# A change to a kernel

A Trainium2 kernel in raw Bass. Each change is traced through the code before it is run; then its result is given, and at the end why.

## The inputs

The reference program's inputs, by name, type and shape:

~~~text
x: float32 [16, 256, 256]
ctx_512: float32 [16, 256, 128]
L0_attn_Wq: float32 [256, 256]
L0_attn_Wk: float32 [256, 256]
L0_attn_Wv: float32 [256, 256]
L0_attn_lambda_params: float32 [4]
L0_attn_g1: float32 [256]
L0_attn_g2: float32 [16]
L0_attn_g3: float32 [256]
L0_attn_W1: float32 [256, 256]
L0_attn_W2: float32 [256, 256]
L0_xattn_Wq: float32 [256, 256]
L0_xattn_bq: float32 [256]
L0_xattn_Wk: float32 [128, 256]
L0_xattn_bk: float32 [256]
L0_xattn_Wv: float32 [128, 256]
L0_xattn_bv: float32 [256]
L0_ffn_wi: float32 [1024, 256]
L0_ffn_bi: float32 [1024]
L0_ffn_wo: float32 [256, 1024]
L0_ffn_bo: float32 [256]
L0_ffn_lora_A: float32 [8, 16, 256]
L0_ffn_lora_B: float32 [8, 1024, 16]
L0_ffn_gate_w: float32 [8, 256]
L0_ffn_gate_b: float32 [8]
~~~

## The kernel

This version passes the check below. Parts that the changes do not touch are left out, as marked.

~~~python
from contextlib import ExitStack
import numpy as np
import concourse.bass as bass
from concourse import mybir
F32 = mybir.dt.float32
F32R = mybir.dt.float32r
BF16 = mybir.dt.bfloat16
ALU = mybir.AluOpType
ACT = mybir.ActivationFunctionType
AX_X = mybir.AxisListType.X
P = 128
UNITS = 16
T = 256
TT = T // P
SU = UNITS // 2
ST = 2 * TT
SW = ST * P
D = 256
KD = D // P
H, HD = 16, 16
# ... lines 21 to 23 left out
SETS = 2
PG = P // (TG * SETS)
ROUNDS = 2
GR = PG // ROUNDS
# ... lines 28 to 30 left out
FT = FF // P
# ... lines 32 to 37 left out
class Unit:
    def __init__(self, pair, offset, least):
        self.pair, self.offset = pair, offset
        self.index = 2 * pair + offset
        self.slot = offset % 2
        self.turn = pair + offset // 2
        self.least = least
    def has(self, back):
        return self.least >= back
    def before(self, back):
        return Unit(self.pair, self.offset - back, self.least - back)
def nth(u, per_unit, k, loops=0):
    return u.index * per_unit + (k + loops * UNITS * per_unit)
def landed(u, dmas=1, loops=0):
    return u.turn * (16 * dmas) + 16 * dmas + loops * SLOT_FULL * dmas
def over_units(eng, units, stages):
    last = max(lag for lag, _ in stages)
    deepest = 4 if last <= 2 else 6
    assert last + 2 <= deepest and units % 2 == 0
    def step(t, pair=None):
        for lag, emit in stages:
            if pair is not None:
                emit(Unit(pair, t - lag, deepest - lag))
            elif 0 <= t - lag < units:
                emit(Unit(0, t - lag, t - lag))
    for t in range(deepest):
        step(t)
    with eng.Fori(deepest // 2, units // 2) as pair:
        for t in range(2):
            step(t, pair)
    for t in range(units, units + last):
        step(t)
def decoder(nc, x, ctx_512, Wq, Wk, Wv, lam, g1, g2, g3, W1, W2,
            xWq, xbq, xWk, xbk, xWv, xbv, wi, bi, wo, bo, lora_A, lora_B, gate_w, gate_b, out):
    assert x.shape == (UNITS, T, D)
    with ExitStack() as ctx:
# ... lines 74 to 76 left out
        def sem(name):
            assert name not in names
            names.add(name)
            return ctx.enter_context(nc.semaphore(name))
        pairs = [ctx.enter_context(nc.psum_tensor(f"banks{i}", [P, 2, 512], F32)) for i in range(4)]
        bank = [pairs[i // 2][:, i % 2] for i in range(8)]
# ... lines 83 to 97 left out
        g2row = sb("g2row", [P, H, HD])
# ... lines 99 to 101 left out
        bic = sb("bic", [P, FT])
# ... lines 103 to 113 left out
        qk_d = nc.dram_tensor("qk_scratch", (SU, ST, 2 * KD, HD, H // 2, P), F32).ap()
        v_d = nc.dram_tensor("v_scratch", (SU, SETS * TG, D, ST * PG), F32).ap()
# ... lines 116 to 127 left out
        with ExitStack() as a:
# ... lines 129 to 143 left out
            g2raw = sb("g2raw", [P, H, HD], F32, a)
# ... lines 145 to 165 left out
        with ExitStack() as a:
            below("project", PROJECT, a)
            xin = sb("xin", [P, 2, ST, D], F32, a)
            p_st = sb("p_st", [P, 2, ST, 6], F32, a)
            p_mv = sb("p_mv", [P, 2, ST, 2], F32, a)
            p_ve = sb("p_ve", [P, 2, ST], F32, a)
            p_rs = sb("p_rs", [P, 2, ST], F32, a)
            p_xn = sb("p_xn", [P, 2, ST, D], F32, a)
            p_xT = [pair(f"p_xT{i}", [P, KD, SW], a) for i in range(2)]
            p_exp = sb("p_exp", [P, 2, 512], F32, a)
            p_elu = sb("p_elu", [P, 2, 512], F32, a)
            p_qk = sb("p_qk", [P, 2, 2 * KD, SW], F32, a)
            p_v = sb("p_v", [P, 2, KD, SW], F32, a)
        p_in = [sem(f"p_in{i}") for i in range(2)]
        p_stats, p_var, p_ved, p_rstd = sem("p_stats"), sem("p_var"), sem("p_var_eps"), sem("p_rstd")
        p_norm, p_turned, p_hi, p_lo = sem("p_norm"), sem("p_turned"), sem("p_hi"), sem("p_lo")
        p_qkd, p_vd, p_negd, p_expd = sem("p_qkd"), sem("p_vd"), sem("p_negd"), sem("p_expd")
        p_elud, p_fin, p_vcopy = sem("p_elud"), sem("p_fin"), sem("p_vcopy")
        p_stored = [sem(f"p_stored{i}") for i in range(2)]
        s_mask = sem("masks_made")
        with ExitStack() as a:
            h_qk = sb("h_qk", [P, 2, 2 * H, P], F32, a)
            h_v = sb("h_v", [P, 2, HD, ST * PG], F32, a)
# ... lines 189 to 195 stand in the diff
        with ExitStack() as a:
            below("mix", MIX, a)
            m_w = sb("m_w", [P, 2, TT, D], F32, a)
            m_x = sb("m_x", [P, 2, TT, D], F32, a)
            m_sq = sb("m_sq", [P, TT, D], F32, a)
            m_ss = sb("m_ss", [P, TT * H], F32, a)
            m_ms = sb("m_ms", [P, 2, TT * H], F32, a)
            m_rh = sb("m_rh", [P, 2, TT * H], F32, a)
            m_n1 = sb("m_n1", [P, TT, D], F32, a)
            m_at = sb("m_at", [P, TT, D], F32, a)
            m_s3 = sb("m_s3", [P, TT], F32, a)
            m_m3 = sb("m_m3", [P, TT], F32, a)
            m_r3 = sb("m_r3", [P, TT], F32, a)
            m_t3 = sb("m_t3", [P, TT, D], F32, a)
            m_a2 = sb("m_a2", [P, 2, TT, D], F32, a)
# ... lines 211 to 215 left out
            brow = sb("brow", [P, D], F32, a)
# ... lines 217 to 224 left out
        with ExitStack() as a:
            borow = sb("borow", [P, D], F32, a)
            nbic = sb("nbic", [P, FT], F32, a)
# ... lines 228 to 276 left out
            f_xb = sb("f_xb", [P, 2, TT, D], F32, a)
            f_hT = pair("f_hT", [P, FT, T], a)
        c_xin = [sem(f"c_xin{i}") for i in range(2)]
        c_cin = [sem(f"c_cin{i}") for i in range(2)]
        c_stats, c_var, c_ved, c_rstd, c_nmrd, c_norm = (sem(n) for n in ("c_stats", "c_var", "c_var_eps", "c_rstd", "c_mean_rstd", "c_norm"))
        c_turned, c_hi, c_lo = sem("c_turned"), sem("c_hi"), sem("c_lo")
        c_xbd, c_rrd, c_rd = sem("c_xbd"), sem("c_rrd"), sem("c_rd")
        c_cturned, c_chi, c_clo = sem("c_cturned"), sem("c_chi"), sem("c_clo")
        c_cnhi, c_cnlo = sem("c_cnhi"), sem("c_cnlo")
        c_u, c_uhi, c_ulo = sem("c_u"), sem("c_uhi"), sem("c_ulo")
        c_s, c_mxd, c_mrd, c_nbd, c_pd, c_invd = sem("c_s"), sem("c_mxd"), sem("c_mrd"), sem("c_nbd"), sem("c_pd"), sem("c_invd")
        c_pturned, c_phi, c_plo = sem("c_pturned"), sem("c_phi"), sem("c_plo")
        c_o, c_ohi, c_olo = sem("c_o"), sem("c_ohi"), sem("c_olo")
        c_f, c_yd = sem("c_f"), sem("c_yd")
        f_stats, f_var, f_ved, f_rstd, f_nmrd, f_norm = (sem(n) for n in ("f_stats", "f_var", "f_var_eps", "f_rstd", "f_mean_rstd", "f_norm"))
        f_turned, f_hi, f_lo = sem("f_turned"), sem("f_hi"), sem("f_lo")
# ... lines 293 to 299 stand in the diff
        f_yd = sem("f_yd")
        def blocks(key, rows, k):
            return [nat[key][:, m, k * P:(k + 1) * P] for m in rows]
        jobs = []
        for k in range(KD):
            jobs.append((blocks("q", (0, 1), k) + blocks("k", (0, 1), k), wqkvT, ("heads", k), k))
        for k in range(KD):
            jobs.append((blocks("v", (0, 1), k), wqkvT, (k, 512, 768), k))
        for key, dst in (("w1", w1T), ("w2", w2T)):
            jobs.append((blocks(key, (0, 1), 0) + blocks(key, (0, 1), 1), dst, None, None))
        EARLY = len(jobs)
        QKV = 2 * KD
        for k in range(KD):
            for half in range(2):
                jobs.append((blocks("wi", range(4 * half, 4 * half + 4), k), wiT, (k, 512 * half, 512 * half + 512), None))
        for j in range(0, FT, 2):
# ... lines 316 to 321 left out
        def target(part, at):
            if at is None:
                return part[:, :, :].rearrange("p a b -> p (a b)")
            if at[0] == "heads":
                return part[:, at[1], 0:512].rearrange("p (c e h) -> p c h e", c=4, e=HD)
            if at[0] == "rows":
                return part[:, at[1]:at[1] + 2, :].rearrange("p a b -> p (a b)")
            if at[0] == "flat":
                return part[:, at[1]:at[1] + 512]
            return part[:, at[0], at[1]:at[2]]
        def from_bank(b, blks, at):
            turned = b[:, 0:len(blks) * P]
            if at is not None and at[0] == "heads":
                return turned.rearrange("p (c h e) -> p c h e", c=4, e=HD)
            return turned
        N_QKV, N_EARLY, N_SMALL, N_LATE, N_ROWS = 3, 5, 4, 4, 4
        f_chain = sem("f_chain")
        s_passed = sem("waits_passed")
        def apart(eng):
# ... lines 341 to 355 stand in the diff
            def first_two(load):
                for n in range(2):
                    load(Unit(0, n, n))
            def but_first_two(load):
                return lambda u: None if isinstance(u.index, int) and u.index < 2 else load(u)
            def with_last(emit, units=UNITS):
                return lambda u: emit() if isinstance(u.index, int) and u.index == units - 1 else None
            def load_x(u):
                if u.has(2):
                    sp.wait_ge(p_norm, nth(u, 1, -1))
                    apart(sp)
                sp.dma_start(xin[:, u.slot], x_s[u.index]).then_inc(p_in[u.slot], 16)
            loads = [(nat[k], w.rearrange("(m p) f -> p m f", p=P)) for k, w in
                     (("q", Wq), ("k", Wk), ("v", Wv), ("w1", W1), ("w2", W2), ("xq", xWq), ("xk", xWk), ("xv", xWv))]
            sp.dma_start(g1c[:, :], g1.rearrange("(k p) -> p k", p=P), allow_slow_non_contiguous=True).then_inc(s_w["g1"], 16)
            for n, (dst, src) in enumerate(loads):
# ... lines 372 to 380 left out
            small = [
                     (lamt[:, :], lam.rearrange("(a n) -> a n", a=1).broadcast_to([P, 4])),
                     (g2raw[:, 0, :], g2.rearrange("(a n) -> a n", a=1).broadcast_to([P, HD])),
# ... lines 384 to 389 left out
            rows = [
                     (g3row[:, :], g3.rearrange("(a n) -> a n", a=1).broadcast_to([P, D])),
                     (bvrow[:, :], xbv.rearrange("(a n) -> a n", a=1).broadcast_to([P, D])),
                     (gbrow[:, :], gate_b.rearrange("(a n) -> a n", a=1).broadcast_to([P, EX])),
                     (bic[:, :], bi.rearrange("(k p) -> p k", p=P))]
            for dst, src in rows:
                sp.dma_start(dst, src, allow_slow_non_contiguous=True).then_inc(s_w["rows"], 16)
            assert (len(loads), len(small), len(late)) == (N_QKV + N_EARLY, N_SMALL, N_LATE)
            assert len(rows) == N_ROWS
            def store_qkv(u):
                for c in range(2 * KD):
                    sp.wait_ge(p_fin, nth(u, 4, c + 1))
                    sp.dma_start(qk_d[u.index, :, c].rearrange("i e h t -> (e h) i t"),
                                 p_qk[:, u.slot, c].rearrange("p (i t) -> p i t", i=ST)).then_inc(p_stored[u.slot], 16)
                for b in range(KD):
                    sp.wait_ge(p_vcopy, nth(u, 2, b + 1))
# ... lines 406 to 420 stand in the diff
                for v in range(2):
                    if u.has(1):
                        sp.wait_ge(stored[v], nth(u, 16, 0))
                        apart(sp)
                    sp.dma_start(w_s[u.index, v], h_wn[:, u.slot, TT * v:TT * v + TT]).then_inc(stored[v], 16)
            def heads_of(n):
                def emit(u):
                    if not isinstance(u.index, int) or u.index != (1, SU - 1)[n]:
                        return
                    if n == 0:
                        sp.wait_ge(s_foldlo, 3)
                        sp.wait_ge(s_wlo, len(jobs))
                    load_qk(Unit(0, n, n))
                    load_v(Unit(0, n, n))
                return emit
            over_units(sp, SU, [(0, but_first_two(load_x)), (1, heads_of(1)), (2, store_qkv), (2, heads_of(0))])
            def load_w(u):
                if u.has(2):
                    sp.wait_ge(m_n1d, nth(u, 1, -1))
                    apart(sp)
                sp.wait_ge(stored[u.slot], landed(u))
                apart(sp)
                sp.dma_start(m_w[:, u.slot], tiles(w_d)[u.index]).then_inc(m_win[u.slot], 16)
            def start_mix():
                first_two(load_w)
            over_units(sp, SU, [(0, but_first_two(load_qk)), (0, but_first_two(load_v)), (2, with_last(start_mix, SU)), (4, store_w)])
            def load_mx(u):
                if u.has(2):
                    sp.wait_ge(m_xad, nth(u, 1, -1))
                apart(sp)
                sp.dma_start(m_x[:, u.slot], x_t[u.index]).then_inc(m_xin[u.slot], 16)
            def store_x1(u):
                sp.wait_ge(m_yd, nth(u, 1, 1))
                apart(sp)
                sp.dma_start(x1_t[u.index], m_y[:, u.slot]).then_inc(stored[u.slot], 16)
            def load_x1(u):
                if u.has(2):
                    sp.wait_ge(c_yd, nth(u, 2, -2))
                    apart(sp)
                sp.wait_ge(stored[u.slot], landed(u, 1, 1))
                apart(sp)
                sp.dma_start(c_x[:, u.slot], x1_t[u.index]).then_inc(c_xin[u.slot], 16)
            def load_context(u):
                if u.has(2):
                    sp.wait_ge(c_cnlo, nth(u, 1, -1))
                    apart(sp)
                    sp.wait_ge(c_cturned, nth(u, 1, -1))
                apart(sp)
                sp.dma_start(c_c[:, u.slot], ctx_t[u.index]).then_inc(c_cin[u.slot], 16)
# ... lines 470 to 473 left out
            over_units(sp, UNITS, [(0, but_first_two(load_w)), (2, load_mx), (2, with_last(start_tail)), (4, store_x1)])
            def store_out(u):
                sp.wait_ge(f_yd, nth(u, 2, 2))
                apart(sp)
                sp.dma_start(out_t[u.index], f_xb[:, u.slot]).then_inc(stored[u.slot], 16)
            over_units(sp, UNITS, [(0, but_first_two(load_x1)), (0, but_first_two(load_context)), (4, store_out)])
# ... lines 480 to 487 left out
        def _(pe):
# ... lines 489 to 525 left out
            def turn(dst, tile):
# ... lines 527 to 531 left out
            def turn_x(u):
# ... lines 533 to 535 left out
                for k in range(KD):
                    for i in range(ST):
# ... lines 538 to 550 left out
                                      lambda p: xT[p][:, k, :], k == 0, k == KD - 1)
                    ins.then_inc(p_qkd, 1)
                return emit
            def project_v(b):
                def emit(u):
                    if u.has(1):
                        pe.wait_ge(p_vcopy, nth(u, 2, b - 1))
                    xT = p_xT[u.slot]
                    for k in range(KD):
                        ins = product(pe, bank[6 + b][:, :], lambda p: wqkvT[p][:, k, 512 + b * P:512 + (b + 1) * P],
                                      lambda p: xT[p][:, k, :], k == 0, k == KD - 1)
                    ins.then_inc(p_vd, 1)
                return emit
            over_units(pe, SU, [(2, project(0)), (2, project(1)), (1, turn_x), (2, project(2)), (2, project(3)), (2, project_v(0)), (2, project_v(1))])
            pe.wait_ge(p_elud, 4 * SU)
            pe.wait_ge(p_vcopy, 2 * SU)
# ... lines 567 to 573 stand in the diff
                        for c in range(SETS):
                            at = PG * c + GR * r + g
                            for i in range(ST):
                                rows = slice(32 * i, 32 * i + HD)
                                by_group = h_qk[rows, u.slot].rearrange("p (b h) (t g) -> p b g (h t)", b=2, t=TG)
                                ins = pe.matmul(bank[i][HT * c:HT * c + HT, g * HT:(g + 1) * HT],
                                                by_group[:, 1, at], by_group[:, 0, at], start=True, stop=True)
                    ins.then_inc(h_sd, 1)
                return emit
            def head_values(r):
                def emit(u):
                    if r == 0:
                        pe.wait_ge(h_vin[u.slot], landed(u, SETS))
                        if not u.has(1):
                            pe.wait_ge(h_zeroed, 1)
                    pe.wait_ge(h_smd, nth(u, 2 * ROUNDS, 2 * (r + 1)))
                    if r or u.has(1):
                        pe.wait_ge(h_wTd, nth(u, SETS * ROUNDS, SETS * r))
                    for g in range(GR):
                        for c in range(SETS):
                            for i in range(ST):
                                ins = pe.matmul(bank[4 + c][32 * i:32 * i + HD, g * HT:(g + 1) * HT],
# ... lines 596 to 600 left out
            def head_turn(q):
                def emit(u):
                    if q == 0:
                        pe.wait_ge(h_wTd, nth(u, SETS * ROUNDS, SETS * ROUNDS))
# ... lines 605 to 610 left out
            over_units(pe, SU, [(1, head_scores(0)), (2, head_values(1)), (3, head_turn(2)), (3, head_turn(3)),
                                (1, head_scores(1)), (1, head_values(0)), (2, head_turn(0)), (2, head_turn(1))])
            pe.wait_ge(h_wnd, 4 * SU)
# ... lines 614 to 619 left out
            ins.then_inc(s_brow, 1)
            def turn_attn(u):
# ... lines 622 to 624 left out
                turn(bank[u.slot], m_a2[:, u.slot]).then_inc(m_turned, 1)
# ... lines 626 to 645 left out
            over_units(pe, UNITS, [(4, hidden), (3, turn_attn), (4, mixed)])
            pe.wait_ge(m_yd, UNITS)
            def turn_cx(u):
                pe.wait_ge(c_norm, nth(u, 1, 1))
                pe.wait_ge(c_clo, nth(u, 1, 1))
                turn(bank[3], c_xn).then_inc(c_turned, 1)
            def turn_context(u):
                pe.wait_ge(c_cin[u.slot], landed(u))
# ... lines 654 to 674 left out
            def turn_p(u):
                pe.wait_ge(c_pd, nth(u, 2, 2))
                turn(bank[0], c_p).then_inc(c_pturned, 1)
# ... lines 678 to 692 left out
            def turn_f(u):
# ... lines 694 to 696 left out
                turn(bank[2], f_xn).then_inc(f_turned, 1)
# ... lines 698 to 721 left out
            def first(j):
                def emit(u):
# ... lines 724 to 726 left out
                    elif u.has(1):
# ... lines 728 to 764 left out
            over_units(pe, UNITS, [(4, fed(1)), (1, scores), (3, first(1)), (3, first(2)), (0, turn_context), (2, turn_f),
# ... lines 766 to 770 left out
        def _(act):
            act.wait_ge(s_w["g1"], 16)
            def high_parts(first, last):
                for n in range(first, last):
                    blks, dst, at, k = jobs[n]
                    act.wait_ge(s_turn, n + 1)
                    act.activation(target(dst[0], at), from_bank(bank[(n + 2) % 4], blks, at), ACT.Copy,
# ... lines 778 to 780 left out
            act.activation(flat(xqT[:, :, :]), bank[4][:, :], ACT.Copy).then_inc(s_foldc, 1)
            act.activation(flat(xkT[:, :, :]), bank[5][:, 0:2 * C], ACT.Copy).then_inc(s_foldc, 1)
# ... lines 783 to 786 left out
            act.activation(flat(mT[0][:, :, :]), bank[6][:, 0:2 * C], ACT.Copy).then_inc(s_folde, 1)
            act.activation(wbkrow[:, :], bank[7][:, 0:D], ACT.Copy).then_inc(s_folde, 1)
            act.activation(bqbk[:, :], bank[7][:, D:D + 1], ACT.Copy).then_inc(s_folde, 1)
            act.activation(bqk[:, :], bank[7][:, D + 8:D + 9], ACT.Copy).then_inc(s_folde, 1)
            act.activation(xwv[0][:, :], nat["xv"][:, 0, :], ACT.Copy).then_inc(s_folde, 1)
            high_parts(len(jobs) - 2, len(jobs))
            def p_split(u):
                if u.has(2):
                    act.wait_ge(p_vd, nth(u, 2, -2))
                for k in range(KD):
                    act.wait_ge(p_turned, nth(u, KD, k + 1))
                    act.activation(p_xT[u.slot][0][:, k, :], bank[k][:, :], ACT.Copy).then_inc(p_hi, 1)
            def p_exps(c):
                def emit(u):
                    act.wait_ge(p_qkd, nth(u, 4, c + 1))
                    if c >= 2 or u.has(1):
                        act.wait_ge(p_elud, nth(u, 4, c - 1))
                    act.activation(p_exp[:, c % 2], bank[2 + c][:, :], ACT.Relu, scale=-1.0).then_inc(p_negd, 1)
                    act.wait_ge(p_negd, nth(u, 4, c + 1))
                    act.activation(p_exp[:, c % 2], p_exp[:, c % 2], ACT.Exp, scale=-1.0).then_inc(p_expd, 1)
                return emit
            def p_values(b):
                def emit(u):
                    act.wait_ge(p_vd, nth(u, 2, b + 1))
                    if b == 0 and u.has(2):
                        act.wait_ge(p_stored[u.slot], u.turn * 96)
                    for c in range(SETS):
                        ins = act.activation(
                            p_v[:, u.slot, b, HT * TG * c:HT * TG * (c + 1)].rearrange("p (t i g) -> p t i g", t=TG, i=ST),
                            bank[6 + b][:, :].rearrange("p (i t s g) -> p s t i g", i=ST, t=TG, s=SETS)[:, c], ACT.Copy)
# ... lines 817 to 826 stand in the diff
                    if r == 0 and u.has(2):
                        act.wait_ge(h_td, nth(u, 4, -4))
                    to = h_wT[:, u.slot].rearrange("p h (t g) -> p (h t) g", t=TG)
                    for c in range(SETS):
                        act.activation(to[:, :, PG * c + GR * r:PG * c + GR * r + GR],
                                       bank[4 + c][:, :].rearrange("p (g x) -> p x g", g=GR), ACT.Copy).then_inc(h_wTd, 1)
                return emit
            def head_natural(q):
                def emit(u):
                    act.wait_ge(h_td, nth(u, 4, q + 1))
                    if q == 0 and u.has(2):
                        for v in range(2):
                            act.wait_ge(stored[v], nth(u, 16, -16))
                    to = h_wn[:, u.slot, :, 4 * q * HD:4 * (q + 1) * HD]
# ... lines 841 to 850 stand in the diff
                    act.wait_ge(m_ssd, nth(u, 1, 0))
                act.activation(flat(m_sq[:, :, :]), flat(m_w[:, u.slot]), ACT.Square).then_inc(m_sqd, 1)
            def m_squares3(u):
                act.wait_ge(m_atd, nth(u, 1, 1))
                if u.has(1):
                    act.wait_ge(m_m3d, nth(u, 1, 0))
                    act.wait_ge(m_t3d, nth(u, 2, 0))
                for i in range(TT):
                    act.activation(m_t3[:, i], m_at[:, i], ACT.Square, accum_out=m_s3[:, i:i + 1]).then_inc(m_s3d, 1)
            def m_split(u):
                act.wait_ge(m_turned, nth(u, 1, 1))
                if u.has(2):
                    act.wait_ge(m_h, nth(u, 1, -1))
                act.activation(flat(m_aT[u.slot][0][:, :, :]), bank[u.slot][:, :], ACT.Copy).then_inc(m_hi, 1)
            def m_gelus(u):
                act.wait_ge(m_h, nth(u, 1, 1))
# ... lines 867 to 872 left out
                act.activation(flat(m_hT[u.slot][0][:, :, :]), m_g[:, :], ACT.Copy).then_inc(m_ghi, 1)
            over_units(act, UNITS, [(4, m_gelus), (3, m_split), (2, m_squares3), (0, m_squares)])
# ... lines 875 to 884 left out
            def c_context(u):
# ... lines 886 to 888 left out
                act.activation(c_cT[0][:, :], bank[3][:, 0:T], ACT.Copy).then_inc(c_chi, 1)
# ... lines 890 to 894 left out
            def c_split(u):
# ... lines 896 to 898 left out
                act.activation(flat(c_xT[0][:, :, :]), bank[3][:, :], ACT.Copy).then_inc(c_hi, 1)
# ... lines 900 to 907 left out
            def c_psplit(u):
# ... lines 909 to 911 left out
                act.activation(flat(c_pT[0][:, :, :]), bank[0][:, :], ACT.Copy).then_inc(c_phi, 1)
            def c_osplit(u):
# ... lines 914 to 916 left out
                act.activation(c_oT[0][:, :], bank[2][:, 0:T], ACT.Copy).then_inc(c_ohi, 1)
# ... lines 918 to 921 left out
            def f_split(u):
# ... lines 923 to 925 left out
                act.activation(flat(f_xT[u.slot][0][:, :, :]), bank[2][:, :], ACT.Copy).then_inc(f_hi, 1)
            def f_adapters(u):
# ... lines 928 to 931 left out
                act.activation(f_lT[:, :], bank[1][:, 0:T], ACT.Copy).then_inc(f_lTd, 1)
                act.activation(f_a[:, :], bank[1][:, T:2 * T], ACT.Copy).then_inc(f_ad_, 1)
# ... lines 934 to 938 left out
            def f_adhigh(u):
# ... lines 940 to 942 left out
                act.activation(flat(f_adT[u.slot][0][:, :, :]), flat(f_ad[:, :, :]), ACT.Copy).then_inc(f_adhi, 1)
            HB = (6, 5, 4, 5)
            def relu(j):
                def emit(u):
                    act.wait_ge(f_base, nth(u, 4, j + 1))
                    if j >= 2 or u.has(1):
                        act.wait_ge(f_hsd, nth(u, 4, j - 1))
                    for c in range(2):
                        f = 2 * j + c
                        ins = act.activation(f_h1[:, j % 2, c * T:(c + 1) * T], bank[HB[j]][:, c * T:(c + 1) * T],
                                             ACT.Relu, bias=bic[:, f:f + 1])
                    ins.then_inc(f_h1d, 1)
                return emit
            def high(j):
                def emit(u):
                    act.wait_ge(f_hsd, nth(u, 4, j + 1))
                    if u.has(1):
                        act.wait_ge(f_fed, nth(u, 4, j - 3))
                    elif j == 0:
# ... lines 962 to 967 stand in the diff
                                    (1, c_exps), (2, f_split), (0, c_context), (3, relu(0)), (3, relu(1)), (1, c_psplit),
                                    (0, c_normalise), (2, f_adapters)])
        @block.vector
        def _(dve):
            dve.memset(mhalf[:, :], -0.5)
            dve.memset(nat["gw"][:, 0, :], 0.0).then_inc(s_gclear, 1)
            dve.memset(onesw[:, :], 1.0).then_inc(s_small, 1)
            dve.wait_ge(s_const, 1)
            dve.tensor_reduce(tokmask[:, :], identf[:, :].rearrange("p (j t) -> p t j", t=TG), AX_X, ALU.add).then_inc(s_mask, 1)
            dve.tensor_reduce(elow[:, :], identf[:, 0:P // 2], AX_X, ALU.add).then_inc(s_mask, 1)
            dve.wait_ge(s_mask, 2)
            dve.tensor_copy(blockmask[:, :].rearrange("p (n t) -> p n t", t=TG),
                            tokmask[:, :].rearrange("p (o t) -> p o t", o=1).broadcast_to([P, 512 // TG, TG]))
            dve.tensor_scalar(ehigh[:, :], elow[:, :], -1.0, 1.0, ALU.mult, ALU.add).then_inc(s_mask, 1)
            def low_parts(first, last):
                for n in range(first, last):
# ... lines 984 to 988 left out
                    else:
                        lo = target(dst[1], at)
                        parts = [(lo, turned, hi)] if at[0] != "heads" else [(lo[:, c], turned[:, c], hi[:, c]) for c in range(4)]
                        for to, src, high in parts:
                            ins = dve.scalar_tensor_tensor(out=to, in0=src, scalar=g1c[:, k:k + 1], in1=high,
                                                           op0=ALU.mult, op1=ALU.subtract)
# ... lines 995 to 997 left out
            dve.tensor_tensor(lprod[:, :], lamt[:, 0:4:2], lamt[:, 1:4:2], ALU.mult).then_inc(s_lam, 1)
            dve.wait_ge(s_small, 1)
            for k in range(2):
                ins = dve.tensor_scalar(bkwide[:, k, :], onesw[:, :], bkc[:, k:k + 1], None, ALU.mult)
            ins.then_inc(s_small, 1)
            dve.tensor_scalar(g2row[:, :, :], g2raw[:, 0:1, :].broadcast_to([P, H, HD]), 1.0 - LAMBDA_INIT, None, ALU.mult)
            def moments(u, stats, src, st, mv, done):
# ... lines 1005 to 1008 left out
                apart(dve)
# ... lines 1010 to 1015 left out
            def p_moments(u):
                dve.wait_ge(p_in[u.slot], landed(u))
                for i in range(ST):
# ... lines 1019 to 1021 left out
                apart(dve)
                for i in range(ST):
                    ins = dve.bn_aggr(p_mv[:, u.slot, i, :], p_st[:, u.slot, i, :])
                ins.then_inc(p_var, 1)
            def p_normalise(u):
# ... lines 1027 to 1029 left out
                for i in range(ST):
                    ins = dve.tensor_scalar(p_xn[:, u.slot, i, :], xin[:, u.slot, i, :], p_mv[:, u.slot, i, 0:1],
                                            p_rs[:, u.slot, i:i + 1], ALU.subtract, ALU.mult)
# ... lines 1033 to 1046 left out
            def prepare_rest(u):
                if not isinstance(u.index, int) or u.index:
# ... lines 1049 to 1052 left out
                dve.tensor_scalar(qfac[:, :], ldiff[:, :], LAMBDA_INIT, HEAD_SCALE, ALU.subtract, ALU.mult).then_inc(s_mask, 1)
                dve.wait_ge(s_mask, 4)
                dve.tensor_tensor(ehigh[:, :], ehigh[:, :], qfac[:, :], ALU.mult).then_inc(s_mask, 1)
                dve.wait_ge(s_mask, 5)
                dve.scalar_tensor_tensor(out=headfac[:, :], in0=elow[:, :], scalar=HEAD_SCALE, in1=ehigh[:, :],
                                         op0=ALU.mult, op1=ALU.add).then_inc(s_foldlo, 1)
# ... lines 1059 to 1063 left out
            over_units(dve, SU, [(1, p_moments), (1, p_normalise), (1, prepare_rest), (2, p_elus(0)), (2, p_elus(1)),
                                 (1, p_low), (2, p_elus(2)), (2, p_elus(3))])
            dve.wait_ge(p_elud, 4 * SU)
# ... lines 1067 to 1069 left out
            def head_masked(r):
                def emit(u):
                    dve.wait_ge(h_sd, nth(u, ROUNDS, r + 1))
                    if u.has(1):
                        dve.wait_ge(h_ed, nth(u, ROUNDS, r + 1 - ROUNDS))
                    for s in range(2):
                        dve.tensor_tensor(h_sm[:, r, 2 * s:2 * s + 2], pairs[s][:, :, :],
                                          blockmask[:, :].rearrange("p (o n) -> p o n", o=1).broadcast_to([P, 2, 512]),
                                          ALU.mult).then_inc(h_smd, 1)
                return emit
            over_units(dve, SU, [(1, head_masked(r)) for r in range(ROUNDS)])
            for i in range(2):
                dve.wait_ge(p_stored[i], 96 * (SU // 2))
            spread = m_y[:, :, :, :].rearrange("p a i (b n) -> p (a i b) n", n=P)
            dve.wait_ge(s_w["rows"], 16 * N_ROWS)
            for f in range(FT):
                ins = dve.tensor_scalar(spread[:, f, :], identf[:, :], 0.0, bic[:, f:f + 1], ALU.mult, ALU.add)
            ins.then_inc(s_bwide, 1)
            def m_sums(u):
# ... lines 1089 to 1091 left out
                dve.tensor_reduce(m_ss[:, :], m_sq[:, :, :].rearrange("p i (h e) -> p (i h) e", e=HD),
                                  AX_X, ALU.add).then_inc(m_ssd, 1)
            def m_heads(u):
                dve.wait_ge(m_rhd, nth(u, 1, 1))
                wide = m_rh[:, u.slot].rearrange("p (n o) -> p n o", o=1).broadcast_to([P, TT * H, HD])
                dve.tensor_tensor(m_n1[:, :, :].rearrange("p i (h e) -> p (i h) e", e=HD),
                                  m_w[:, u.slot].rearrange("p i (h e) -> p (i h) e", e=HD), wide, ALU.mult).then_inc(m_n1d, 1)
# ... lines 1099 to 1101 left out
                for i in range(TT):
                    ins = dve.tensor_tensor(m_at[:, i], m_n1[:, i], g2row[:, :, :].rearrange("p h e -> p (h e)"), ALU.mult)
                ins.then_inc(m_atd, 1)
            def m_third(u):
                dve.wait_ge(m_r3d, nth(u, 1, 1))
                dve.wait_ge(m_s3d, nth(u, 2, 2))
                for i in range(TT):
                    ins = dve.scalar_tensor_tensor(out=m_t3[:, i], in0=m_at[:, i], scalar=m_r3[:, i:i + 1],
                                                   in1=g3row[:, :], op0=ALU.mult, op1=ALU.mult)
# ... lines 1111 to 1116 left out
            def m_with_x(u):
                dve.wait_ge(m_xin[u.slot], landed(u))
# ... lines 1119 to 1128 left out
            def m_residual(u):
                dve.wait_ge(m_o, nth(u, 1, 1))
                dve.wait_ge(m_xad, nth(u, 1, 1))
                if u.has(2):
                    dve.wait_ge(stored[u.slot], u.turn * 16 + 1 * SLOT_FULL)
                dve.tensor_tensor(flat(m_y[:, u.slot]), bank[4 + u.slot][:, :], flat(m_xa[:, u.slot]), ALU.add).then_inc(m_yd, 1)
            dve.wait_ge(s_w["rows"], 16 * N_ROWS)
            over_units(dve, UNITS, [(3, m_third), (3, m_sum), (2, m_heads), (4, m_gsplit), (3, m_low), (3, m_with_x),
                                    (4, m_residual), (0, m_sums)])
            def c_moments(u):
                dve.wait_ge(c_xin[u.slot], landed(u))
# ... lines 1140 to 1175 left out
            def c_residual(u):
# ... lines 1177 to 1179 left out
                if u.has(2):
                    dve.wait_ge(f_xbd, nth(u, 1, -1))
                    dve.wait_ge(f_norm, nth(u, 1, -1))
                for i in range(TT):
                    dve.scalar_tensor_tensor(out=c_y[:, u.slot, i], in0=bank[0][:, i * D:(i + 1) * D],
                                             scalar=c_inv[:, i:i + 1], in1=c_x[:, u.slot, i],
                                             op0=ALU.mult, op1=ALU.add).then_inc(c_yd, 1)
# ... lines 1187 to 1197 left out
                ins.then_inc(chain["sem"], 1)
                dve.wait_ge(chain["sem"], nth(u, LINKS, chain["n"]))
# ... lines 1200 to 1208 left out
            def f_rank(u):
# ... lines 1210 to 1212 left out
                ins = dve.tensor_tensor(f_sc[:, :, :], f_ex[:, :, :],
                                        f_iv[:, :].rearrange("p (i o) -> p i o", o=1).broadcast_to([P, TT, EX]), ALU.mult)
# ... lines 1215 to 1220 left out
                link(u, dve.tensor_tensor(equal, equal, tril[:, :, :].rearrange("p (o e) j -> p o (e j)", o=1)
                                          .broadcast_to([P, TT, EX * EX]), ALU.mult))
# ... lines 1223 to 1233 left out
            def f_gate(u):
                link(u, dve.scalar_tensor_tensor(out=flat(f_top[:, :, :]), in0=flat(f_rk[:, :, :]), scalar=1.5,
                                                 in1=flat(f_sc[:, :, :]), op0=ALU.is_lt, op1=ALU.mult))
# ... lines 1237 to 1241 left out
                if u.has(2):
                    dve.wait_ge(stored[u.slot], u.turn * 16 + 2 * SLOT_FULL)
                for i in range(TT):
                    ins = dve.scalar_tensor_tensor(out=f_xb[:, u.slot, i], in0=borow[:, :], scalar=f_vs[:, u.slot, i:i + 1],
                                                   in1=c_y[:, u.slot, i], op0=ALU.mult, op1=ALU.add)
                ins.then_inc(f_xbd, 1)
            def f_masked(u):
# ... lines 1249 to 1253 left out
                for m in range(2):
                    dve.tensor_tensor(f_ad[:, m], f_a[:, :], bank[2][:, m * T:(m + 1) * T], ALU.mult).then_inc(f_adm, 1)
# ... lines 1256 to 1262 left out
            def total(j):
                def emit(u):
# ... lines 1265 to 1268 left out
                    for c in range(2):
                        f = 2 * j + c
                        ins = dve.scalar_tensor_tensor(out=f_hs[:, j % 2, c * T:(c + 1) * T], in0=bank[HB[j]][:, c * T:(c + 1) * T],
                                                       scalar=nbic[:, f:f + 1], in1=f_h1[:, j % 2, c * T:(c + 1) * T],
                                                       op0=ALU.max, op1=ALU.add)
                    ins.then_inc(f_hsd, 1)
                return emit
            def f_residual(u):
                dve.wait_ge(f_fed, nth(u, 4, 4))
                dve.wait_ge(f_xbd, nth(u, 1, 1))
                for i in range(TT):
                    dve.scalar_tensor_tensor(out=f_xb[:, u.slot, i], in0=bank[7][:, i * D:(i + 1) * D],
                                             scalar=f_vs[:, u.slot, i:i + 1], in1=f_xb[:, u.slot, i],
                                             op0=ALU.mult, op1=ALU.add).then_inc(f_yd, 1)
            dve.wait_ge(s_w["rows"], 16 * (N_ROWS + 1))
            dve.wait_ge(s_browd, 1)
# ... lines 1285 to 1292 stand in the diff
                                    (2, f_rank), (4, f_residual)])
        @block.gpsimd
        def _(pool):
            pool.memset(identf[:, :], 0.0).then_inc(s_cleared, 1)
            pool.memset(tril[:, :, :], 1.0).then_inc(s_cleared, 1)
            pool.wait_ge(s_cleared, 2)
            pool.affine_select(out=identf[:, :], in_=identf[:, :], compare_op=ALU.not_equal, fill=1.0, base=0,
                               pattern=[[-1, P]], channel_multiplier=1).then_inc(s_const, 1)
            pool.affine_select(out=tril[:, :, :], in_=tril[:, :, :], compare_op=ALU.is_gt, fill=0.0, base=0,
                               pattern=[[1, EX], [-1, EX]], channel_multiplier=0)
            pool.wait_ge(s_const, 1)
            pool.tensor_copy(identb[:, :], identf[:, :])
            def rstd(u, step_sem, ready, src, scale, add, tmp, out_ap, width, done, loops=0):
                pool.wait_ge(*ready)
                apart(pool)
                pool.tensor_scalar(tmp, src, scale, add, ALU.mult, ALU.add).then_inc(step_sem, 1)
                pool.wait_ge(step_sem, nth(u, 1, 1, loops))
                pool.tensor_tensor(out_ap, tmp, mhalf[:, 0:width], ALU.pow).then_inc(done, 1)
            def p_rstds(u):
                if u.has(2):
                    pool.wait_ge(p_norm, nth(u, 1, -1))
                rstd(u, p_ved, (p_var, nth(u, 1, 1)), p_mv[:, u.slot, :, 1], 1.0 + RMS_EPS, RMS_EPS * LN_EPS,
                     p_ve[:, u.slot], p_rs[:, u.slot], ST, p_rstd)
            def p_final(c):
                def emit(u):
# ... lines 1318 to 1320 left out
                    if c == 0 and u.has(2):
                        pool.wait_ge(p_stored[u.slot], u.turn * 96)
                    apart(pool)
                    pool.tensor_scalar(p_qk[:, u.slot, c], p_elu[:, c % 2], -1.0, headfac[:, 0:1] if c < KD else 1.0,
                                       ALU.add, ALU.mult).then_inc(p_fin, 1)
                return emit
            over_units(pool, SU, [(1, p_rstds), (2, p_final(0)), (2, p_final(1)), (2, p_final(2)), (2, p_final(3))])
            def m_rheads(u):
                if u.has(2):
                    pool.wait_ge(m_n1d, nth(u, 1, -1))
                rstd(u, m_msd, (m_ssd, nth(u, 1, 1)), m_ss[:, :], 1.0 / HD, RMS_EPS, m_ms[:, u.slot], m_rh[:, u.slot], TT * H, m_rhd)
# ... lines 1332 to 1335 left out
            over_units(pool, UNITS, [(1, m_rheads), (2, m_rthird)])
            def scales(u, step_sem, var, mv, tmp, rs, nm, rstd_done, mean_done):
                rstd(u, step_sem, (var, nth(u, 1, 1)), mv[:, :, 1], 1.0, LN_EPS, tmp, rs, TT, rstd_done)
                pool.wait_ge(rstd_done, nth(u, 1, 1))
                apart(pool)
                for i in range(TT):
                    ins = pool.tensor_scalar(nm[:, i:i + 1], mv[:, i, 0:1], rs[:, i:i + 1], -1.0, ALU.mult, ALU.mult)
# ... lines 1343 to 1347 left out
            def c_constant(u):
# ... lines 1349 to 1351 left out
                pool.tensor_tensor(c_rr[:, :, :], c_xn[:, :, :],
                                   wbkrow[:, :].rearrange("p (o n) -> p o n", o=1).broadcast_to([P, TT, D]), ALU.mult).then_inc(c_rrd, 1)
            def c_natural(u):
                pool.wait_ge(c_cin[u.slot], landed(u))
# ... lines 1356 to 1358 left out
                apart(pool)
                pool.tensor_scalar(hi, flat(c_c[:, u.slot]), 1.0, 0.0, ALU.mult, ALU.add).then_inc(c_cnhi, 1)
# ... lines 1361 to 1371 left out
            def remainder(j):
                def emit(u):
# ... lines 1374 to 1376 left out
                    elif j == 0:
# ... lines 1378 to 1382 left out
            over_units(pool, UNITS, [(4, remainder(3)), (0, c_rstds), (0, c_natural), (3, remainder(0)), (0, c_with_bias),
# ... lines 1384 to 1403 left out
~~~

## The check

Each version is built for the chip and then run in the instruction-level simulator with its race detector on. The run must end, and the outputs must be finite and agree with the reference within bounds. A version can fail by a data race, a semaphore race, a deadlock, NaN or inf, wrong values, a read of memory that it has not written, or a refusal by the build. The simulator fills memory that was never written with NaN and refuses most reads of bytes that still belong to an earlier tile.

## Change 1, to the kernel above

~~~diff
--- before.py
+++ after.py
@@ -189,7 +189,7 @@
             h_sm = sb("h_sm", [P, ROUNDS, ST, 512], F32, a)
             h_wT = sb("h_wT", [P, 2, H, P], F32, a)
             h_wn = sb("h_wn", [P, 2, ST, D], F32, a)
-        h_qkin = [sem(f"h_qkin{i}") for i in range(2)]
+        h_qkin = [[sem(f"h_qkin{i}{k}") for k in range(2)] for i in range(2)]
         h_vin = [sem(f"h_vin{i}") for i in range(2)]
         h_zeroed = sem("h_zeroed")
         h_sd, h_smd, h_ed, h_wTd, h_td, h_wnd = (sem(n) for n in ("h_scores", "h_masked", "h_values", "h_wT", "h_turned", "h_wn"))
@@ -293,7 +293,7 @@
         f_la, f_lTd, f_ad_, f_lturned = sem("f_la"), sem("f_lTd"), sem("f_acopied"), sem("f_lturned")
         f_top1, f_exd, f_vsd, f_md = sem("f_top1"), sem("f_exd"), sem("f_vsd"), sem("f_md")
         f_mT, f_adm, f_adhi, f_adlo = sem("f_mT"), sem("f_adm"), sem("f_adhi"), sem("f_adlo")
-        f_xbd, s_nbic = sem("f_xbd"), sem("bias_negated")
+        f_xbd = sem("f_xbd")
         s_bwide, s_brow, s_browd, s_borow = sem("bias_spread"), sem("bias_product"), sem("bias_row"), sem("out_bias")
         f_base, f_more, f_fed = sem("f_base"), sem("f_more"), sem("f_fed")
         f_h1d, f_hsd, f_hhi, f_hlo = sem("f_h1d"), sem("f_hsd"), sem("f_hhi"), sem("f_hlo")
@@ -341,15 +341,6 @@
             eng.sem_inc(s_passed, 1)
         def flat(ap):
             return ap.rearrange("p a b -> p (a b)")
-        def q_k_tiles(eng, u, which):
-            if u.has(2):
-                eng.wait_ge(h_sd, nth(u, ROUNDS, -ROUNDS))
-                apart(eng)
-            eng.wait_ge(p_stored[u.slot], landed(u, 6))
-            apart(eng)
-            for i in which:
-                eng.dma_start(h_qk[32 * i:32 * i + HD, u.slot].rearrange("x (c h) t -> x c (h t)", c=2 * KD),
-                              qk_d[u.index, i].rearrange("c e h t -> e c (h t)")).then_inc(h_qkin[u.slot], 16)
         block = ctx.enter_context(nc.Block())
         @block.sync
         def _(sp):
@@ -406,15 +397,29 @@
                     sp.dma_start(v_d[u.index][:, b * P:(b + 1) * P].rearrange("x p n -> p x n"),
                                  p_v[:, u.slot, b].rearrange("p (x n) -> p x n", x=SETS * TG)).then_inc(p_stored[u.slot], 16)
             def load_qk(u):
-                q_k_tiles(sp, u, range(ST) if isinstance(u.index, int) and u.index < 2 else range(ST // 2))
+                if u.has(2):
+                    sp.wait_ge(h_sd, nth(u, ROUNDS, -ROUNDS))
+                    apart(sp)
+                sp.wait_ge(p_stored[u.slot], landed(u, 6))
+                apart(sp)
+                for i in range(ST):
+                    if i >= 2:
+                        sp.wait_ge(h_qkin[u.slot][i % 2], u.turn * 32 + 16)
+                        apart(sp)
+                    sp.dma_start(h_qk[32 * i:32 * i + HD, u.slot].rearrange("x (c h) t -> x c (h t)", c=2 * KD),
+                                 qk_d[u.index, i].rearrange("c e h t -> e c (h t)")).then_inc(h_qkin[u.slot][i % 2], 16)
             def load_v(u):
                 if u.has(2):
                     sp.wait_ge(h_ed, nth(u, ROUNDS, -ROUNDS))
                 apart(sp)
                 for c in range(SETS):
+                    sp.wait_ge(h_qkin[u.slot][c], u.turn * 32 + 32)
+                    apart(sp)
                     sp.dma_start(h_v[HT * c:HT * c + HT, u.slot].rearrange("p e n -> p (e n)"),
                                  v_d[u.index, TG * c:TG * c + TG].rearrange("t (h e) n -> h t (e n)", e=HD)
                                  ).then_inc(h_vin[u.slot], 16)
+                sp.wait_ge(h_vin[u.slot], landed(u, SETS))
+                apart(sp)
             def store_w(u):
                 sp.wait_ge(h_wnd, nth(u, 4, 4))
                 apart(sp)
@@ -567,7 +572,8 @@
             def head_scores(r):
                 def emit(u):
                     if r == 0:
-                        pe.wait_ge(h_qkin[u.slot], landed(u, 2 * KD))
+                        for k in range(2):
+                            pe.wait_ge(h_qkin[u.slot][k], landed(u, 2))
                     if r or u.has(1):
                         pe.wait_ge(h_smd, nth(u, 2 * ROUNDS, 2 * r))
                     for g in range(GR):
@@ -817,10 +823,6 @@
                     ins.then_inc(p_vcopy, 1)
                 return emit
             over_units(act, SU, [(2, p_exps(0)), (2, p_exps(1)), (1, p_split), (2, p_exps(2)), (2, p_exps(3)), (2, p_values(0)), (2, p_values(1))])
-            def load_q_k(u):
-                if isinstance(u.index, int) and u.index < 2:
-                    return
-                q_k_tiles(act, u, range(ST // 2, ST))
             def head_rows(r):
                 def emit(u):
                     act.wait_ge(h_ed, nth(u, ROUNDS, r + 1))
@@ -841,10 +843,8 @@
                     turned = bank[6 + q % 2][:, :].rearrange("p (h i c) -> p i h c", h=4, i=ST)
                     act.activation(to.rearrange("p i (h e) -> p i h e", e=HD), turned[:, :, :, 0:HD], ACT.Copy).then_inc(h_wnd, 1)
                 return emit
-            over_units(act, SU, [(2, head_rows(1)), (0, load_q_k), (3, head_natural(2)), (3, head_natural(3)),
+            over_units(act, SU, [(2, head_rows(1)), (3, head_natural(2)), (3, head_natural(3)),
                                  (1, head_rows(0)), (2, head_natural(0)), (2, head_natural(1))])
-            act.wait_ge(s_brow, 1)
-            act.activation(brow[:, :], bank[7][:, 0:D], ACT.Copy).then_inc(s_browd, 1)
             def m_squares(u):
                 act.wait_ge(m_win[u.slot], landed(u))
                 if u.has(1):
@@ -962,6 +962,8 @@
                         act.wait_ge(m_yd, UNITS)
                     act.activation(flat(f_hT[0][:, 2 * j:2 * j + 2, :]), f_hs[:, j % 2], ACT.Copy).then_inc(f_hhi, 1)
                 return emit
+            act.wait_ge(s_brow, 1)
+            act.activation(brow[:, :], bank[7][:, 0:D], ACT.Copy).then_inc(s_browd, 1)
             act.wait_ge(s_w["rows"], 16 * N_ROWS)
             over_units(act, UNITS, [(2, c_osplit), (4, high(0)), (1, c_split), (3, f_exps), (4, relu(2)), (1, c_queries),
                                     (4, high(1)), (4, relu(3)), (4, high(2)), (2, f_normalise), (3, f_adhigh), (4, high(3)),
@@ -1285,8 +1287,8 @@
             dve.scalar_tensor_tensor(out=borow[:, :], in0=borow[:, :], scalar=2.0, in1=brow[:, :],
                                      op0=ALU.mult, op1=ALU.add).then_inc(s_borow, 1)
             dve.wait_ge(s_borow, 1)
-            dve.tensor_scalar(nbic[:, :], bic[:, :], -1.0, None, ALU.mult).then_inc(s_nbic, 1)
-            dve.wait_ge(s_nbic, 1)
+            dve.tensor_scalar(nbic[:, :], bic[:, :], -1.0, None, ALU.mult).then_inc(s_borow, 1)
+            dve.wait_ge(s_borow, 2)
             over_units(dve, UNITS, [(2, f_moments), (4, total(2)), (1, c_usplit), (4, total(3)), (1, c_constant), (3, f_masked),
                                     (1, c_max), (3, f_adlow), (0, c_moments), (2, f_low), (3, f_gate), (0, c_clow), (1, c_plow),
                                     (3, total(0)), (3, total(1)), (1, c_olow), (2, f_shift), (0, c_low), (1, c_residual),
~~~

### Trace

1. Hunks in order.
 - `h_qkin` becomes four semaphores, `[slot][k]`, where it was two.
 - `s_nbic` is deleted.
 - `q_k_tiles` is deleted.
 - `load_qk` issues all four tiles on SP, with waits before tiles 2 and 3. `load_v` gains a wait before each load and one after both.
 - `head_scores` waits on two semaphores.
 - Act's `load_q_k` is deleted and leaves the heads schedule.
 - The copy of `bank[7][:, 0:D]` into `brow` moves from before Act's mix loop to after it.
 - The `nbic` increment goes to `s_borow`, with a wait for 2.

2. Counts on `h_qkin`. Tiles i=0 and i=2 increment `[slot][0]`, and i=1 and i=3 increment `[slot][1]`, 16 each, so a turn adds 32 to each. PE waits `landed(u, 2)` = `turn*32 + 32`.
 - Unit 0 waits for 32 on both.
 - Unit 4 (slot 0, turn 2) waits for 96.
 - Unit 7 (slot 1, turn 3) waits for 128.
 Three earlier turns plus the current one give 4*32 = 128, so the counts agree.

3. Can the half-turn wait be met by the wrong DMA? The DMA page of the Trainium skill warns that two DMAs in flight on one semaphore can fill each other's count. Tile 2 goes out only after `sp.wait_ge(h_qkin[u.slot][i % 2], u.turn * 32 + 16)`. For unit 2 that is 48: the prior turn's 32 plus tile 0's full 16. The prior 32 is known complete, because SP first waits `h_sd >= 2`, and unit 0's scores ran only after PE saw 32 on both semaphores. Tile 2 is therefore alone in flight on `[0][0]`, and tile 3 likewise on `[0][1]`. The wait has one set of increments that can meet it.

4. Overwrite of `h_qk`. Slot 0 is rewritten for unit 2 after `nth(u, ROUNDS, -ROUNDS)` = 4-2 = 2, both score rounds of unit 0. For unit 7 it is 12, which covers unit 5. The source `qk_d` is guarded by `p_stored[u.slot] >= landed(u, 6)`: 96 for unit 0, 192 for unit 2, 384 for unit 7. Those are six full stores per turn. The destination rows `32*i` to `32*i+16` are the rows PE reads.

5. Early units. SP's project loop has deepest 4. `heads_of(0)` fires for index 1 at t=3, after `store_qkv(0)` at t=2 and `store_qkv(1)` at t=3. `heads_of(1)` fires for index 7 at lag 1, t=8, and loads unit 1, stored at t=3. Neither takes `has(2)`, and the old code likewise put all four tiles of units 0 and 1 on SP. Tiles of units 2 to 7 that Act issued are now in `range(ST)`. No tile is missing or loaded twice.

6. Do the new waits in `load_v` block SP for ever? They ask for `turn*32 + 32` on `h_qkin[u.slot][0]` and `[1]`, produced by DMAs already issued in the `load_qk` just before. The last asks `h_vin[u.slot] >= turn*32 + 32`, produced by the two DMAs above it. All need only DMA completion.
 The surrounding waits at t=4: `load_qk(4)` needs `h_sd >= 6` and `load_v(4)` needs `h_ed >= 6`. `head_values(1)` of unit 2 is at PE t=4, behind scores of unit 3, whose load was at SP t=3. It needs `h_wTd >= 10`, from Act's `head_rows(0)` of unit 2 at Act t=3. Act's first wait on `stored` is `head_natural(0)` of unit 2 at Act t=4, value 16, later than that. SP then reaches `store_w(0)`, so the chain moves. At t=7, `load_v(7)` needs `h_ed >= 12`, which is unit 5, whose round 1 is at PE t=7. That stands behind scores of unit 6, loaded at SP t=6. Act's `head_rows(0)` of unit 5 at t=6 stands behind `head_natural(0)` of unit 3 at t=5, needing `stored` 32 from `store_w(1)` at SP t=5. No cycle appears.

7. Orders lost with Act's `load_q_k`. Act used to wait on `h_sd` and `p_stored` there. `head_rows(r)` waits `h_ed` itself, and `h_wT` reuse waits `h_td`. The old waits at Act t=2 covered only `p_stored[0] >= 192`, not the stores of units 4 and 6. They could not have protected `h_wn` from project buffers still being stored.

8. Order lost at the head of Act's mix loop, where `s_brow` is no longer awaited. Is `m_sq` written too early over heads or project bytes? The last `head_natural(3)` waits `h_td >= 32`, so all PE turns are done, and PE's queue puts every scores and values matmul before them. Scores of unit 7 needed `h_qkin`, which SP fed only after `p_stored[1] >= 384`. Unit 6 gives the same for `p_stored[0]`. PE's head work and the project stores are still ordered; DVE's `spread` and the `brow` product are not. `spread` is a view of `m_y`, allocated apart from `m_sq`, and Act does not write `m_y`. `m_aT` waits `m_turned`, which PE raises after the product. The product's own operands are in lines left out.

9. Does bank 7 survive until the moved copy? Printed mix uses are `bank[u.slot]` (0, 1) for `turn_attn` and `bank[4 + u.slot]` (4, 5) for the residual. The destination of `hidden` lies in lines 626 to 645, left out, so it stays open. After the mix, PE's `turn_context` and `turn_cx` feed bank 3. Products need Act's high parts (`c_chi`, `c_hi`), issued behind the copy on Act's strict FIFO queue. Bank 7's printed writer, the `fed` group read by `f_residual`, comes after `f_hhi` from Act. No printed write reaches bank 7 first.

10. `brow` itself: it was live across the whole mix in the passing kernel, so no mix buffer can lie on it. Until DVE's `borow` read, nothing unordered could have written it either. The new write precedes that read by `s_browd`. Could the move deadlock? DVE waits `s_browd` only after its mix loop, and Act reaches the copy after its own mix loop, with `s_brow` raised before PE's. A PE wait on `s_browd` inside the unseen lines would close a cycle; none is printed.

11. `s_borow`: the first increment gives 1, DVE waits 1, then `nbic` gives 2 and DVE waits 2. Both increments are DVE's and the wait separates them. `nbic` and `borow` are ready before `over_units`.

12. Names and space. `h_qkin00` to `h_qkin11` are distinct. Semaphores change by +2 and -1, net one more; the NeuronCore has 256. The total cannot be formed with lines left out. No SBUF buffer is added.

13. Weighing: no fault follows from printed lines. Open are bank 7 during `hidden`, a hidden `s_browd` wait, and the semaphore total. The riskiest new access is Act's late read of bank 7. Against later use it is closed by Act's queue order ahead of every `c_hi` and `f_hhi`; against mix use, only by the printed bank choices. The reload of `h_qk` is closed by `sp.wait_ge(h_sd, nth(u, ROUNDS, -ROUNDS))`. The forecast is that the version passes.

Verdict before the run: it passes the check (chance of passing: 84 in 100).

### Result

The version passed the check. It also gave the right result on a Trainium2 chip.

## Why change 1 passed

A near version failed with a semaphore race:

~~~text
SemaphoreRace: SP (I-121) waits for semaphore $143 h_qkin0 >= 16, which can be met by SP (I-118) (incremented it to 16) and also by SP (I-119) (incremented it to 32): on hardware the wait may pass after either.
~~~

From that version to this one (the hunks that bear on the fault; 2 others are left out):

~~~diff
--- before.py
+++ after.py
@@ -190,5 +190,5 @@
             h_wT = sb("h_wT", [P, 2, H, P], F32, a)
             h_wn = sb("h_wn", [P, 2, ST, D], F32, a)
-        h_qkin = [sem(f"h_qkin{i}") for i in range(2)]
+        h_qkin = [[sem(f"h_qkin{i}{k}") for k in range(2)] for i in range(2)]
         h_vin = [sem(f"h_vin{i}") for i in range(2)]
         h_zeroed = sem("h_zeroed")
@@ -397,13 +397,4 @@
                     sp.dma_start(v_d[u.index][:, b * P:(b + 1) * P].rearrange("x p n -> p x n"),
                                  p_v[:, u.slot, b].rearrange("p (x n) -> p x n", x=SETS * TG)).then_inc(p_stored[u.slot], 16)
-            def in_flight(u, n, most):
-                past = n - most
-                if past >= ST:
-                    sp.wait_ge(h_vin[u.slot], u.turn * 16 * SETS + 16 * (past - ST + 1))
-                    apart(sp)
-                elif past >= 0:
-                    sp.wait_ge(h_qkin[u.slot], u.turn * 16 * ST + 16 * (past + 1))
-                    apart(sp)
-            MOST = 2
             def load_qk(u):
                 if u.has(2):
@@ -413,18 +404,21 @@
                 apart(sp)
                 for i in range(ST):
-                    in_flight(u, i, MOST)
+                    if i >= 2:
+                        sp.wait_ge(h_qkin[u.slot][i % 2], u.turn * 32 + 16)
+                        apart(sp)
                     sp.dma_start(h_qk[32 * i:32 * i + HD, u.slot].rearrange("x (c h) t -> x c (h t)", c=2 * KD),
-                                 qk_d[u.index, i].rearrange("c e h t -> e c (h t)")).then_inc(h_qkin[u.slot], 16)
+                                 qk_d[u.index, i].rearrange("c e h t -> e c (h t)")).then_inc(h_qkin[u.slot][i % 2], 16)
             def load_v(u):
                 if u.has(2):
                     sp.wait_ge(h_ed, nth(u, ROUNDS, -ROUNDS))
+                apart(sp)
+                for c in range(SETS):
+                    sp.wait_ge(h_qkin[u.slot][c], u.turn * 32 + 32)
                     apart(sp)
-                for c in range(SETS):
-                    in_flight(u, ST + c, MOST)
                     sp.dma_start(h_v[HT * c:HT * c + HT, u.slot].rearrange("p e n -> p (e n)"),
                                  v_d[u.index, TG * c:TG * c + TG].rearrange("t (h e) n -> h t (e n)", e=HD)
                                  ).then_inc(h_vin[u.slot], 16)
-                for n in range(MOST):
-                    in_flight(u, ST + SETS + n, MOST)
+                sp.wait_ge(h_vin[u.slot], landed(u, SETS))
+                apart(sp)
             def store_w(u):
                 sp.wait_ge(h_wnd, nth(u, 4, 4))
@@ -579,5 +573,6 @@
                 def emit(u):
                     if r == 0:
-                        pe.wait_ge(h_qkin[u.slot], landed(u, 2 * KD))
+                        for k in range(2):
+                            pe.wait_ge(h_qkin[u.slot][k], landed(u, 2))
                     if r or u.has(1):
                         pe.wait_ge(h_smd, nth(u, 2 * ROUNDS, 2 * r))
~~~

The riskiest place is `load_qk`, where SP throttles its loads by waiting for part of a turn's count. Tiles 0 and 1 are in flight together. In the near version both added 16 to `h_qkin[u.slot]`, and `in_flight(u, 2, MOST)` waited for 16. The message names exactly this: `h_qkin0 >= 16` can be met by I-118 or by I-119, so it did not show that tile 0 had landed.

Now tile i increments `h_qkin[u.slot][i % 2]`. Before tile 2, only tile 0 has added to `[0]` in this turn, so `u.turn * 32 + 16` has one source. The same holds for tiles 1 and 3 on `[1]`. In `load_v`, `u.turn * 32 + 32` has only tile 2 or tile 3 left to meet it. Turns stay apart through the `h_sd` wait: the scores behind it ran only after PE saw both full counts.

The two loads on `h_vin[u.slot]` still share a semaphore, but the wait is for `landed(u, SETS)`, the full total, which needs both. The passing kernel likewise waited only for the total of 64 per turn on `h_qkin`.

The rule comes from the message and the Trainium skill's DMA page: DMAs in flight on one semaphore can fill each other's partial count.

The trace in hindsight. The forecast was right. Step 3 decided it: one increment in flight per semaphore at each partial wait, with 32 + 16 = 48 for unit 2. Step 2's 32, 96 and 128 and step 6's last `h_vin` value recount correctly. Step 6 treated the `h_vin` wait only as a hang risk; that both loads must land for the full 32 went unsaid. Steps 8, 9, 10 and 12 left open the product's operands, the bank used by `hidden`, a possible unseen `s_browd` wait and the semaphore total; the pass settles these for the check. Step 9 also inferred the order of the `fed` and context work partly from left-out lines.

To carry over. When a change limits how many DMAs are in flight by waiting for part of a semaphore's count, list every DMA that may still be adding to that semaphore. A partial count is sound only if each increment it does not count is ordered after the wait or after the increments it counts; otherwise wait for the full total or split the semaphore.
